# A change to a kernel

A Trainium2 kernel in raw Bass. Each change is traced through the code before it is run; then its result is given, and at the end why.

## The inputs

The reference program's inputs, by name, type and shape:

~~~text
x: float32 [1, 2048, 256]
ctx_2048: float32 [1, 1601, 512]
mask_S_fk1: float32 [2048]
mask_S_fk0: float32 [2048]
L0_xattn_Wq: float32 [256, 1024]
L0_xattn_Wk: float32 [512, 1024]
L0_xattn_Wv: float32 [512, 1024]
L0_xattn_Wo: float32 [1024, 256]
L0_xattn_bo: float32 [256]
L0_xattn_token_indices_A: int32 [2]
L0_xattn_token_indices_B: int32 [2]
L1_xattn_wq: float32 [256, 256]
L1_xattn_wk: float32 [512, 64]
L1_xattn_wv: float32 [512, 64]
L1_xattn_wo: float32 [256, 256]
L1_xattn_norm_w: float32 [256]
L2_xattn_Wq: float32 [256, 1024]
L2_xattn_Wk: float32 [512, 1024]
L2_xattn_Wv: float32 [512, 1024]
L2_xattn_Wo: float32 [1024, 256]
L2_xattn_bo: float32 [256]
L2_xattn_token_indices_A: int32 [2]
L2_xattn_token_indices_B: int32 [2]
L3_xattn_Wq: float32 [256, 1024]
L3_xattn_Wk: float32 [512, 1024]
L3_xattn_Wv: float32 [512, 1024]
L3_xattn_Wo: float32 [1024, 256]
L3_xattn_bo: float32 [256]
L3_xattn_token_indices_A: int32 [2]
L3_xattn_token_indices_B: int32 [2]
~~~

## The kernel

This version passes the check below. Parts that the changes do not touch are left out, as marked.

~~~python
from contextlib import ExitStack
import numpy as np
import concourse.bass as bass
from concourse import mybir
from concourse.alu_op_type import AluOpType as ALU
F32 = mybir.dt.float32
F32R = mybir.dt.float32r
I32 = mybir.dt.int32
ACT = mybir.ActivationFunctionType
AX = mybir.AxisListType
P128 = 128
BIG, HEADS, D = 3, 16, 64
GROUPS, D1 = 4, 16
ROUNDS = HEADS // GROUPS
NQ, NK, C, CC = 2048, 1601, 256, 512
PAIRS = HEADS // 2
QT, KT = NQ // P128, -(-NK // P128)
KREST = NK - (KT - 1) * P128
KP = NK + 1
KCH = [(0, 402), (402, 400), (802, 400), (1202, 400)]
TOK = 10
JQ = NQ // 512
CT, CCT = C // P128, CC // P128
NP = 6
STEPS = 2 * KT
UNITS = 2 * STEPS
SUNITS = QT * len(KCH)
SUPPRESS, SCALE, EPS = 20.0, 0.125, 1e-5
NROWS = 5
NONE = 4096
SCALE1 = D1 ** -0.5
QD = 32
MROW = 3 * QD + D1
GUNITS = KT * JQ
GSTEPS = range(1, KT - 1)
def s_units(step):
    first, steps = 2, STEPS - 2
    if step < first:
        return range(0)
    a, b = step - first, step - first + 1
    return range(a * SUNITS // steps, b * SUNITS // steps)
def adds(alone):
    owner = {}
    for u in range(UNITS):
        t, jj = u // 2 % KT, u % 2
        if t > 0:
            owner[u] = "dve" if jj == 1 and t >= 2 and (alone or t % 2 == 0) else "pool"
    at = {u: UNITS if u == max(v for v in owner if owner[v] == e) else u + 1 for u, e in owner.items()}
    return owner, at
def g_s_units(t):
    if t not in GSTEPS:
        return []
    a = t - GSTEPS.start
    return list(range(a * SUNITS // len(GSTEPS), (a + 1) * SUNITS // len(GSTEPS)))
def number(eng, v):
    return v if isinstance(v, int) else eng.snap(v)
def words(ap):
    return ap.bitcast(F32)
def rows_of(t):
    return KREST if t == KT - 1 else P128
class Pair:
    def __init__(self, eng, n, start, ahead=()):
        self.eng, self.n, self.start, self.made = eng, n, start, {}
        self.ahead = {(m, c): number(eng, n * m + c) for m, c in ahead}
    def wait(self, sem, per_pair, plus):
        plus += self.start.get(sem.name, 0)
        if (per_pair, plus) in self.ahead:
            self.eng.wait_ge(sem, self.ahead[per_pair, plus])
            return
        if per_pair not in self.made:
            self.made[per_pair] = number(self.eng, self.n * per_pair)
        self.eng.wait_ge(sem, self.made[per_pair] + plus)
def attention_layers(nc, a):
    with ExitStack() as ctx:
        def sb(name, shape, dt=F32):
            return ctx.enter_context(nc.sbuf_tensor(name, shape, dt))
        start = {}
        def sem(name):
            return ctx.enter_context(nc.semaphore(name))
        def from_one(name):
            start[name] = 1
            return sem(name)
# ... lines 83 to 91 left out
        rawK = sb("rawK", [128, KP])
        rawQ = sb("rawQ", [128, NQ])
        rawV = sb("rawV", [128, NK])
        V = sb("V", [128, KT, 128])
        Q1 = [sb(f"Q1_{b}", [128, NQ], F32R) for b in range(2)]
        Q2 = [sb(f"Q2_{b}", [128, NQ], F32R) for b in range(2)]
        K1 = [sb(f"K1_{b}", [128, KP], F32R) for b in range(2)]
        K2 = [sb(f"K2_{b}", [128, KP], F32R) for b in range(2)]
        KS = [sb(f"KS_{b}", [128, KP], F32R) for b in range(2)]
        P = sb("P", [128, NP, 512])
        acc = sb("acc", [128, 2, 2, 512])
        Oraw = sb("Oraw", [128, 2, 512])
        R = sb("R", [128, 512])
# ... lines 105 to 114 left out
        KG = [K1[0], K1[1], K2[0], K2[1]]
# ... lines 116 to 121 left out
        PG = [P[:, i, :] for i in range(NP)] + [acc[:, i // 2, i % 2, :] for i in range(3)]
        Z = acc[:, 1, 1, :]
        ST = [ctx.enter_context(nc.psum_tensor(f"ST{i}", [128, 512], F32)) for i in range(4)]
        SS = [ctx.enter_context(nc.psum_tensor(f"SS{i}", [128, 512], F32)) for i in range(2)]
        OB = ctx.enter_context(nc.psum_tensor("OB", [128, 512], F32))
        ZB = ctx.enter_context(nc.psum_tensor("ZB", [128, 512], F32))
        GB = [SS[0], SS[1], OB, ZB]
        GS = [SS[0], SS[1], ZB]
# ... lines 130 to 146 left out
        pe_kq = sem("pe_kq")
        act_kq = sem("act_kq")
        pe_v = sem("pe_v")
        act_vraw = sem("act_vraw")
        pe_vt = sem("pe_vt")
        act_v = sem("act_v")
        pe_o = from_one("pe_o")
        dve_x = from_one("dve_x")
        act_hi = sem("act_hi")
        dve_lo = sem("dve_lo")
        pe_s = sem("pe_s")
        dve_s = from_one("dve_s")
        dve_m = from_one("dve_m")
        pe_m = sem("pe_m")
        dve_mrow = from_one("dve_mrow")
        d_m = sem("d_m")
        pe_st = from_one("pe_st")
        act_p = sem("act_p")
        pool_acc = from_one("pool_acc")
        dve_acc = from_one("dve_acc")
        acc_sem = {"pool": pool_acc, "dve": dve_acc}
        pe_pv = from_one("pe_pv")
        act_o = from_one("act_o")
# ... lines 170 to 194 left out
        gpool_on = sem("gpool_on")
        def add_unit(eng, name, pr, g, u, alone):
            owner, at = adds(alone)
            if owner.get(u) != name:
# ... lines 199 to 205 left out
            else:
                pr.wait(acc_sem[owner[u - 2]], 2 * UNITS, g * UNITS + at[u - 2])
                eng.tensor_tensor(out, out, P[0:rows_of(t), u % NP, :], ALU.add).then_inc(done, raised)
        def wait_added(pr, g, u, alone):
            owner, at = adds(alone)
            u = u + 2 if u // 2 % KT == 0 else u
            pr.wait(acc_sem[owner[u]], 2 * UNITS, g * UNITS + at[u])
        block = ctx.enter_context(nc.Block())
        x_land = [rawQ[:, :].rearrange("p (t c) -> p t c", c=C), On[:, :].rearrange("p (t c) -> p t c", c=C)]
        ctx_land = [P[:, i, :] for i in range(6)] + [acc[:, i // 2, i % 2, :] for i in range(4)] \
            + [Oraw[:, i, :] for i in range(2)] + [R[0:KREST, :]]
        XH = QT // 2
        x_out = xq[:, :, :].rearrange("p a b -> p (a b)").rearrange("p (t c) -> p t c", c=C)
        @block.sync
        def _(sp):
# ... lines 221 to 235 left out
            for b in range(2):
                o = 64 * (1 - b)
                for r in range(4):
                    sp.dma_start(words(Q2[b][o + 1 + r:o + 2 + r, :]), words(Q1[r % 2][r // 2:r // 2 + 1, :])).then_inc(d_biasrow, 16)
            sp.wait_ge(d_biasrow, 128)
            def load_kq(n):
                sp.dma_start(wk[:, :, :], a["wk"][n, :, :, :]).then_inc(d_wkq, 16)
                sp.dma_start(wq[:, :, :], a["wq"][n, :, :, :]).then_inc(d_wkq, 16)
            def max_row(b, pr, g):
                pr.wait(dve_mrow, 2, g + 1)
                o = 64 * (1 - b)
                sp.dma_start(words(Q2[b][o:o + 1, :]).rearrange("o (t p) -> o t p", p=128), words(mrow[:, :])).then_inc(d_m, 16)
            def pair(l, p, last):
                n = number(sp, l * PAIRS + p)
                n1, n2 = number(sp, n + 1), number(sp, n + 2)
                pr = Pair(sp, n, start, [(2, 3), (8, 9)] + ([] if last else [(8, 16), (2, 4), (4, 8)]))
                max_row(1, pr, 1)
                if not last:
                    pr.wait(pe_kq, 8, 16)
                    load_kq(n2)
                    max_row(0, pr, 2)
                    pr.wait(pe_v, 4, 8)
                    sp.dma_start(wv[:, :, :], a["wv"][n2, :, :, :]).then_inc(d_wv, 16)
                pr.wait(pe_o, 8, 8)
                sp.dma_start(wo[:, :], a["wo"][n1, :, :]).then_inc(d_wo, 16)
            def big_layer(l):
                n0 = number(sp, l * PAIRS)
                n1 = number(sp, n0 + 1)
                written, rows_made = number(sp, l * (8 * PAIRS) + 1), number(sp, l * TOK + TOK)
                pr = Pair(sp, n0, start, [(8, 8), (4, 4), (2, 2)])
                sp.wait_ge(pe_o, written)
                sp.dma_start(rawK[0:NROWS, :], a["key"][:, :]).then_inc(d_layer, 16)
                sp.dma_start(tok_i[:, :], a["tok"][l, :, :]).then_inc(d_layer, 16)
                sp.dma_start(bo[:, :], a["bo"][l, :, :]).then_inc(d_layer, 16)
                sp.wait_ge(dve_tok, rows_made)
                for b in range(2):
                    o = 64 * (1 - b)
                    sp.dma_start(words(K2[b][o:o + NROWS, :]), words(K1[1][0:NROWS, :])).then_inc(d_ext, 16)
                    sp.dma_start(words(KS[b][o + 1:o + NROWS, :]), words(K1[1][1:NROWS, :])).then_inc(d_ext, 16)
                pr.wait(pe_kq, 8, 8)
                load_kq(n1)
                pr.wait(pe_v, 4, 4)
                sp.dma_start(wv[:, :, :], a["wv"][n1, :, :, :]).then_inc(d_wv, 16)
                max_row(0, pr, 0)
                with sp.Fori(0, PAIRS - 1) as p:
                    pair(l, p, False)
                pair(l, PAIRS - 1, True)
            def stack(to, hi, lo, order, done):
                for i, part in enumerate(order):
                    rows = QD if i < 3 else D1
                    src = (hi, lo)[part]
                    sp.dma_start(words(to[i * QD:i * QD + rows, :]), src[0:rows, :]).then_inc(done, 16)
            def group_q(pr, h):
                g = h % GROUPS
                if g == 0:
                    pr.wait(gdve_q, 4, 4 * (h // GROUPS + 1))
                elif h >= 2:
                    pr.wait(gpe_st, GROUPS * GUNITS, (h - 1) * GUNITS)
                q = slice(g * QD, g * QD + QD)
                stack(Q1[h % 2], words(Q4hi[q, :]), words(Q4lo[q, :]), (0, 1, 0, 1), gd_q)
            def group_max(pr, h):
                pr.wait(gdve_mrow, GROUPS, h + 1)
                sp.dma_start(words(Q1[h % 2][MROW:MROW + 1, :]).rearrange("o (t p) -> o t p", p=128),
                             words(mrow[:, :])).then_inc(gd_m, 16)
            def group_layer():
                sp.wait_ge(dve_x, 8 * PAIRS + 1)
# ... lines 302 to 308 left out
                for g in range(GROUPS):
                    k = slice(g * QD, g * QD + QD)
                    stack(KG[g], words(K4hi[k, :]), words(K4lo[k, :]), (0, 0, 1, 1), gd_k)
                pr = Pair(sp, 0, start)
# ... lines 313 to 333 left out
                sp.wait_ge(pool_clear, 3)
                sp.dma_start(words(Q2[0][64 + 1:64 + NROWS, :]), words(Q2[1][1:NROWS, :])).then_inc(gd_bias, 16)
                sp.wait_ge(gd_bias, 16)
            big_layer(0)
# ... lines 338 to 350 left out
        def _(gp):
# ... lines 352 to 359 left out
            def pair(n, last):
                pr = Pair(gp, n, start)
                for g in range(2):
                    for u in range(UNITS):
                        add_unit(gp, "pool", pr, g, u, last and g == 1)
            def big_layer(l):
                with gp.Fori(0, PAIRS - 1) as p:
                    pair(number(gp, l * PAIRS + p), False)
                pair(number(gp, l * PAIRS + PAIRS - 1), True)
            def group_divide(pr, h):
                g = h % GROUPS
                pr.wait(gdve_r, GROUPS, h + 1)
                if g == 0 and h > 0:
                    pr.wait(gpe_o, 8, 8 * (h // GROUPS))
                for j in range(JQ):
                    q = slice(j * QD, j * QD + QD)
                    gp.tensor_tensor(On[g * QD:g * QD + QD, j * 512:(j + 1) * 512], Oraw[q, h % 2, :], R[q, :],
                                     ALU.mult).then_inc(gpool_on, 1)
            big_layer(0)
            gp.wait_ge(dve_x, 8 * PAIRS + 1)
            for k in KG:
                gp.memset(words(k[3 * QD:4 * QD, :]), 1.0).then_inc(pool_ones, 1)
            gp.wait_ge(pool_ones, GROUPS)
            gp.memset(V[:, :, :].rearrange("p t (g d) -> p (t g) d", g=GROUPS)[:, :, D1:QD], 1.0).then_inc(pool_ones, 1)
# ... lines 384 to 392 left out
            for m, o in ((Q2[0], 64), (K2[0], 64), (K2[1], 0)):
                gp.memset(words(m[o:o + 64, :]), 0.0).then_inc(pool_clear, 1)
            with gp.Fori(0, BIG - 1) as l:
                big_layer(gp.snap(l + 1))
        @block.tensor
        def _(pe):
# ... lines 399 to 418 left out
            NSET = QT // 2 + KT + 1
            def project_kq(pr, n, first_waits):
                pr.wait(d_wkq, 32, 32 * (n + 1))
                for i in range(8):
# ... lines 423 to 425 left out
                    else:
                        pr.wait(act_kq, 8, 8 * n + i - 3)
                    b = ST[i % 4]
                    if i < 4:
                        o, w = KCH[i]
                        for ct in range(CCT):
                            last = pe.matmul(b[:, 0:w], wk[:, ct, :], ctxT[:, ct, o:o + w],
                                             start=ct == 0, stop=ct == CCT - 1)
                    else:
                        j = i - 4
                        for ct in range(CT):
# ... lines 437 to 441 left out
            def project_v(pr, n, first_waits):
                pr.wait(d_wv, 16, 16 * (n + 1))
                for i, (o, w) in enumerate(KCH):
                    first_waits(i)
                    w = min(w, NK - o)
                    for ct in range(CCT):
                        last = pe.matmul(ST[i][:, 0:w], wv[:, ct, :], ctxT[:, ct, o:o + w],
                                         start=ct == 0, stop=ct == CCT - 1)
                    last.then_inc(pe_v, 1)
            def transpose_v(pr, n):
                pr.wait(act_vraw, 4, 4 * (n + 1))
                for i in range(4):
                    for t in range(4 * i, min(4 * i + 4, KT)):
                        k, c = rows_of(t), t - 4 * i
                        last = pe.transpose(ST[i][0:k, c * 128:(c + 1) * 128], rawV[:, t * 128:t * 128 + k], ident[:, :])
                    last.then_inc(pe_vt, 1)
            def s_tile(pr, g, i):
                b = g % 2
                if i == 0:
                    pr.wait(act_hi, 10, 5 * (g + 1))
                    pr.wait(dve_mrow, 2, g)
                    pr.wait(dve_s, 2 * SUNITS, g * SUNITS)
                if i >= 2:
                    pr.wait(dve_s, 2 * SUNITS, g * SUNITS + i - 1)
                qt, (o, w) = i // len(KCH), KCH[i % len(KCH)]
                pe.matmul(SS[i % 2][:, 0:w], Q2[b][:, qt * 128:(qt + 1) * 128], KS[b][:, o:o + w],
                          start=True, stop=True).then_inc(pe_s, 1)
            def transpose_max(pr, g):
                pr.wait(dve_m, 2, g + 1)
                pe.transpose(SS[0][0:QT, 0:128], negm[:, :], ident[:, :]).then_inc(pe_m, 1)
            def sums(pr, g, c2, alone=False):
                for jj in range(2):
                    wait_added(pr, g, (c2 + 1) * 2 * KT - 2 + jj, alone)
                pr.wait(dve_r, 4, 2 * g + c2)
                for jj in range(2):
                    last = pe.matmul(ZB[64 * jj:64 * jj + 64, :], ones[:, 0:64], acc[:, c2, jj, :],
                                     start=True, stop=True)
                last.then_inc(pe_z, 1)
            def attend(pr, g, first_waits, other):
                b = g % 2
                def scores(s, jj):
                    c2, t = s // KT, s % KT
                    k, u, j = rows_of(t), 2 * s + jj, 2 * c2 + jj
                    if u >= 4:
                        pr.wait(act_p, 2 * UNITS, g * UNITS + u - 3)
                    bank = ST[u % 4][0:k, :]
                    pe.matmul(bank, K1[b][:, t * 128:t * 128 + k], Q1[b][:, j * 512:(j + 1) * 512],
                              start=True, stop=False)
                    pe.matmul(bank, K2[b][:, t * 128:t * 128 + k], Q2[b][:, j * 512:(j + 1) * 512],
                              start=False, stop=True).then_inc(pe_st, 1)
                def s_next(tiles, last=False):
                    for i in tiles if last else tiles[:1]:
                        s_tile(pr, other, i)
                    return tiles[1:]
                first_waits()
                pr.wait(act_hi, 10, 5 * (g + 1))
                pr.wait(dve_lo, 4, 2 * (g + 1))
                pr.wait(d_m, 32, 16 * (g + 1))
                for jj in range(2):
                    scores(0, jj)
                for s in range(STEPS):
                    c2, t = s // KT, s % KT
                    k = rows_of(t)
                    tiles = [] if other is None else list(s_units(s))
                    for jj in range(2):
                        if s + 1 < STEPS:
                            scores(s + 1, jj)
                        tiles = s_next(tiles)
                    pr.wait(act_p, 2 * UNITS, g * UNITS + 2 * s + 2)
                    if t == 0:
                        pr.wait(act_o, 4, 2 * g + c2)
                    for jj in range(2):
                        last = pe.matmul(OB[64 * jj:64 * jj + 64, :], V[0:k, t, 64 * b:64 * b + 64],
                                         P[0:k, (2 * s + jj) % NP, :], start=t == 0, stop=t == KT - 1)
                    last.then_inc(pe_pv, 1)
                    s_next(tiles, last=True)
                    if s == KT + 3:
                        sums(pr, g, 0, other is None)
            def output(pr, first_waits):
                pr.wait(d_wo, 16, 16)
                pr.wait(dve_on, 8, 8)
                for i in range(CT * JQ):
                    ct, j = i // JQ, i % JQ
                    if i == 0:
                        first_waits()
                    if i >= 4:
                        pr.wait(dve_x, 8, i - 3)
                    pe.matmul(ST[i % 4][:, :], wo[:, ct * 128:(ct + 1) * 128], On[:, j * 512:(j + 1) * 512],
                              start=True, stop=True).then_inc(pe_o, 1)
            def pair(l, p, last):
                pr = Pair(pe, number(pe, l * PAIRS + p), start)
                def before_a():
                    pr.wait(dve_x, 8, 0)
                    pr.wait(act_v, 4, 4)
                attend(pr, 0, before_a, 1)
                if last:
                    transpose_max(pr, 1)
                    sums(pr, 0, 1)
                else:
                    kq = project_kq(pr, 1, lambda: pr.wait(act_p, 2 * UNITS, UNITS))
                    next(kq)
                    transpose_max(pr, 1)
                    sums(pr, 0, 1)
                    for _ in kq:
                        pass
                attend(pr, 1, lambda: pr.wait(act_kq, 8, 8 if last else 16), None if last else 2)
                if last:
                    sums(pr, 1, 1, True)
                    output(pr, lambda: pr.wait(act_p, 2 * UNITS, 2 * UNITS))
                else:
                    project_v(pr, 1, lambda i: pr.wait(act_p, 2 * UNITS, 2 * UNITS) if i == 0 else None)
                    transpose_max(pr, 2)
                    sums(pr, 1, 1)
                    transpose_v(pr, 1)
                    output(pr, lambda: pr.wait(act_v, 4, 8))
            def big_layer(l):
                pe.wait_ge(act_set, NSET)
                pe.wait_ge(dve_x, number(pe, l * (8 * PAIRS) + 1))
                pr = Pair(pe, number(pe, l * PAIRS), start)
                kq = project_kq(pr, 0, lambda: None)
                next(kq)
                pe.wait_ge(dve_xq, number(pe, l + 1))
                for _ in kq:
                    pass
                project_v(pr, 0, lambda i: pr.wait(act_kq, 8, 5 + i))
                transpose_v(pr, 0)
                pe.wait_ge(d_ext, number(pe, l * 64 + 64))
                for i in range(SUNITS):
                    s_tile(pr, 0, i)
                transpose_max(pr, 0)
                with pe.Fori(0, PAIRS - 1) as p:
                    pair(l, p, False)
                pair(l, PAIRS - 1, True)
            def group_project(pr, rnd):
                pr.wait(gd_wq, 16, 16 * (rnd + 1))
                for j in range(JQ):
                    for ct in range(CT):
                        last = pe.matmul(ST[j][:, :], gwq[:, ct, :], xq[:, ct, j * 512:(j + 1) * 512],
                                         start=ct == 0, stop=ct == CT - 1)
                    last.then_inc(gpe_q, 1)
# ... lines 582 to 595 left out
            def group_transpose_max(pr, h):
                pr.wait(gdve_m, GROUPS, h + 1)
                pe.transpose(SS[0][0:QT, 0:128], negm[:, :], ident[:, :]).then_inc(gpe_m, 1)
            def group_sums(pr, h):
                pr.wait(gact_o, GROUPS, h + 1)
                if h > 0:
                    pr.wait(gact_z, GROUPS, h)
                pe.matmul(ZB[:, :], sel[:, :], Oraw[:, h % 2, :], start=True, stop=True).then_inc(gpe_z, 1)
            def group_attend(pr, h, other):
                g = h % GROUPS
                def scores(t, j):
                    k = rows_of(t)
                    if t > 0:
                        pr.wait(gact_p, GROUPS * GUNITS, h * GUNITS + JQ * (t - 1) + j + 1)
                    pe.matmul(ST[j][0:k, :], KG[g][0:MROW + 1, t * 128:t * 128 + k],
                              Q1[h % 2][0:MROW + 1, j * 512:(j + 1) * 512], start=True, stop=True).then_inc(gpe_st, 1)
                pr.wait(gd_m, GROUPS * 16, 16 * (h + 1))
                for j in range(JQ):
# ... lines 614 to 637 left out
            def group_output(pr):
                pr.wait(gd_wo, 16, 16)
                pr.wait(gpool_on, 4 * GROUPS, 4 * GROUPS)
                for i in range(CT * JQ):
                    ct, j = i // JQ, i % JQ
                    if i >= 4:
                        pr.wait(gdve_x, 8, i - 3)
                    pe.matmul(ST[i % 4][:, :], gwo[:, ct * 128:(ct + 1) * 128], On[:, j * 512:(j + 1) * 512],
                              start=True, stop=True).then_inc(gpe_o, 1)
                pr.wait(gdve_x, 8, 8)
            def all_p(pr, h):
                pr.wait(gact_p, GROUPS * GUNITS, (h + 1) * GUNITS)
# ... lines 650 to 716 left out
        def _(act):
            act.sem_inc(act_o, 1)
            def copy(out, in_):
                return act.activation(out, in_, ACT.Copy)
            for i in range(QT // 2):
                act.wait_ge(pe_set, i + 1)
                copy(xacc[:, :, 2 * i * 128:(2 * i + 2) * 128].rearrange("p c (t q) -> p c t q", t=2),
                     ST[i % 4][:, :].rearrange("p (t c q) -> p c t q", t=2, c=2)).then_inc(act_set, 1)
            for t in range(KT):
                i = QT // 2 + t
                k = rows_of(t)
                act.wait_ge(pe_set, i + 1)
                copy(ctxT[:, :, t * 128:t * 128 + k],
                     ST[i % 4][:, :].rearrange("p (c k) -> p c k", c=CCT)[:, :, 0:k]).then_inc(act_set, 1)
            copy(ctxT[:, :, NK:KP], ST[(QT // 2 + KT - 1) % 4][:, :].rearrange("p (c k) -> p c k", c=CCT)
                 [:, :, KREST - 1:KREST]).then_inc(act_set, 1)
            def raw_kq(pr, n, which):
                for i in which:
                    pr.wait(pe_kq, 8, 8 * n + i + 1)
                    if i < 4:
                        o, w = KCH[i]
                        copy(rawK[:, o:o + w], ST[i % 4][:, 0:w]).then_inc(act_kq, 1)
                    else:
                        copy(rawQ[:, (i - 4) * 512:(i - 3) * 512], ST[i % 4][:, :]).then_inc(act_kq, 1)
            def hi_k(pr, n, g):
                b = g % 2
                own, other = slice(64 * b, 64 * b + 64), slice(64 * (1 - b), 64 * (1 - b) + 64)
                pr.wait(act_kq, 8, 8 * n + 4)
                for out in (K1[b][own, :], K1[b][other, :], KS[b][own, :]):
                    copy(out, rawK[own, :]).then_inc(act_hi, 1)
            def hi_q(pr, n, g):
                b = g % 2
                own = slice(64 * b, 64 * b + 64)
                pr.wait(act_kq, 8, 8 * n + 8)
                for out in (Q1[b][own, :], Q2[b][own, :]):
                    copy(out, rawQ[own, :]).then_inc(act_hi, 1)
            def raw_v(pr, n):
                for i, (o, w) in enumerate(KCH):
                    w = min(w, NK - o)
                    pr.wait(pe_v, 4, 4 * n + i + 1)
                    copy(rawV[:, o:o + w], ST[i][:, 0:w]).then_inc(act_vraw, 1)
            def tiles_v(pr, n):
                for i in range(4):
                    pr.wait(pe_vt, 4, 4 * n + i + 1)
                    c = min(4, KT - 4 * i)
                    k = rows_of(4 * i + c - 1)
                    copy(V[0:k, 4 * i:4 * i + c, :], ST[i][0:k, 0:c * 128].rearrange("k (t d) -> k t d", d=128))\
                        .then_inc(act_v, 1)
            def take_o(pr, g, c2):
                pr.wait(pe_pv, 2 * STEPS, g * STEPS + (c2 + 1) * KT)
                pr.wait(dve_on, 8, 4 * g)
                copy(Oraw[:, c2, :], OB[:, :]).then_inc(act_o, 1)
            def attend(pr, g, alone):
                for s in range(STEPS):
                    k = rows_of(s % KT)
                    for jj in range(2):
                        u = 2 * s + jj
                        pr.wait(pe_st, 2 * UNITS, g * UNITS + u + 1)
                        v = u - NP
                        if v >= 0:
                            pr.wait(pe_pv, 2 * STEPS, g * STEPS + v // 2 + 1)
                            wait_added(pr, g, v, alone)
                        elif u == 0:
                            pr.wait(pe_pv, 2 * STEPS, g * STEPS)
                            for done in (pool_acc, dve_acc):
                                pr.wait(done, 2 * UNITS, g * UNITS)
                        act.activation(P[0:k, u % NP, :], ST[u % 4][0:k, :], ACT.Exp, scale=SCALE).then_inc(act_p, 1)
                    if s == KT:
                        take_o(pr, g, 0)
                take_o(pr, g, 1)
            def pair(l, p, last):
                pr = Pair(act, number(act, l * PAIRS + p), start)
                attend(pr, 0, False)
                if not last:
                    pr.wait(dve_lo, 4, 4)
                    raw_kq(pr, 1, range(0, 4))
                    pr.wait(pe_st, 2 * UNITS, UNITS)
                    hi_k(pr, 1, 2)
                    raw_kq(pr, 1, range(4, 8))
                    hi_q(pr, 1, 2)
                attend(pr, 1, last)
                if not last:
                    pr.wait(pe_st, 2 * UNITS, 2 * UNITS)
                    hi_k(pr, 1, 3)
                    raw_v(pr, 1)
                    hi_q(pr, 1, 3)
                    tiles_v(pr, 1)
            def big_layer(l):
                act.wait_ge(act_set, QT // 2 + KT + 1)
                act.wait_ge(dve_x, number(act, l * (8 * PAIRS) + 1))
                pr = Pair(act, number(act, l * PAIRS), start)
                act.wait_ge(dve_tok, number(act, l * TOK + TOK))
                raw_kq(pr, 0, range(0, 4))
                act.wait_ge(d_ext, number(act, l * 64 + 64))
                hi_k(pr, 0, 0)
                raw_kq(pr, 0, range(4, 8))
                hi_q(pr, 0, 0)
                raw_v(pr, 0)
                tiles_v(pr, 0)
                hi_k(pr, 0, 1)
                hi_q(pr, 0, 1)
                with act.Fori(0, PAIRS - 1) as p:
                    pair(l, p, False)
                pair(l, PAIRS - 1, True)
            def group_hi(pr, rnd):
                for j in range(JQ):
                    pr.wait(gpe_q, 4, 4 * rnd + j + 1)
                    if rnd > 0 and j == 0:
                        pr.wait(gd_q, GROUPS * 64, GROUPS * 64)
                    copy(Q4hi[:, j * 512:(j + 1) * 512], ST[j][:, :]).then_inc(gact_q, 1)
            def group_take_z(pr, h):
                pr.wait(gpe_z, GROUPS, h + 1)
                if h > 0:
                    pr.wait(gdve_r, GROUPS, h)
                copy(Z, ZB[:, :]).then_inc(gact_z, 1)
            def group_attend(pr, h):
                for t in range(KT):
                    k = rows_of(t)
                    for j in range(JQ):
                        u = JQ * t + j
                        pr.wait(gpe_st, GROUPS * GUNITS, h * GUNITS + u + 1)
                        if u >= len(PG) or h > 0:
                            v = max(u - len(PG), -1) + 1
                            pr.wait(gpe_pv, GROUPS * KT, h * KT + -(-v // JQ))
                        act.activation(PG[u % len(PG)][0:k, :], ST[j][0:k, :], ACT.Exp, scale=SCALE1)\
                            .then_inc(gact_p, 1)
                        if u == JQ and h > 0:
                            group_take_z(pr, h - 1)
                pr.wait(gpe_pv, GROUPS * KT, (h + 1) * KT)
                if h > 1:
                    pr.wait(gpool_on, 4 * GROUPS, 4 * (h - 1))
                elif h == 1:
                    pr.wait(gpe_z, GROUPS, 1)
                copy(Oraw[:, h % 2, :], OB[:, :]).then_inc(gact_o, 1)
            def group_layer():
                act.wait_ge(dve_x, 8 * PAIRS + 1)
# ... lines 853 to 859 left out
                for i, (o, w) in enumerate(KCH):
                    act.wait_ge(gpe_k, i + 1)
                    copy(K4hi[:, o:o + w], ST[i][:, 0:w]).then_inc(gact_k, 1)
                for i, (o, w) in enumerate(KCH):
                    w = min(w, NK - o)
                    act.wait_ge(gpe_v, i + 1)
                    copy(rawV[:, o:o + w], GB[i][:, 0:w]).then_inc(gact_vraw, 1)
                for i in range(4):
                    act.wait_ge(gpe_vt, i + 1)
# ... lines 869 to 896 left out
        def _(dve):
            for s in (dve_s, dve_mrow, dve_r, dve_x, dve_on, dve_m, dve_acc):
                dve.sem_inc(s, 1)
            for b in range(2):
                o = 64 * (1 - b)
                for m in (Q2[b], K2[b], KS[b]):
                    dve.memset(words(m[o:o + 64, :]), 0.0).then_inc(dve_zero, 1)
            dve.wait_ge(d_m, 16)
            m = xq[0:2, 0, :]
            dve.tensor_scalar(m, m, -1.0, 1.0, ALU.mult, ALU.add).then_inc(dve_set, 1)
            dve.wait_ge(dve_set, 1)
            dve.tensor_scalar(m, m, -SUPPRESS / SCALE, None, ALU.mult).then_inc(dve_bias, 1)
            dve.wait_ge(dve_bias, 1)
            dve.tensor_copy(Q1[0][0:2, :], m).then_inc(dve_bias, 1)
            dve.wait_ge(dve_bias, 2)
            dve.tensor_tensor(Q1[1][0:2, :], m, Q1[0][0:2, :], ALU.subtract).then_inc(dve_bias, 1)
            dve.wait_ge(pool_set, 4)
            dve.tensor_scalar(first_row[:, :], tok[:, 7:8].bitcast(I32), 0.0, None, ALU.is_equal).then_inc(dve_set, 1)
            dve.wait_ge(d_biasrow, 128)
            def lo_parts(pr, g):
                b = g % 2
                own, other = slice(64 * b, 64 * b + 64), slice(64 * (1 - b), 64 * (1 - b) + 64)
                pr.wait(act_hi, 10, 5 * (g + 1))
                dve.tensor_tensor(K2[b][own, :], rawK[own, :], K1[b][own, :], ALU.subtract).then_inc(dve_lo, 1)
                dve.tensor_tensor(Q1[b][other, :], rawQ[own, :], Q1[b][own, :], ALU.subtract).then_inc(dve_lo, 1)
            def s_max(pr, g, i):
                w = KCH[i % len(KCH)][1]
                if i == 0:
                    pr.wait(dve_m, 2, g)
                pr.wait(pe_s, 2 * SUNITS, g * SUNITS + i + 1)
                dve.tensor_reduce(mpart[:, i // len(KCH), i % len(KCH):i % len(KCH) + 1], SS[i % 2][:, 0:w],
                                  AX.X, ALU.max).then_inc(dve_s, 1)
            def head_max(pr, g):
                pr.wait(dve_s, 2 * SUNITS, (g + 1) * SUNITS)
                dve.tensor_reduce(negm[:, :], mpart[:, :, :], AX.X, ALU.max, negate=True).then_inc(dve_m, 1)
            def max_row(pr, g):
                pr.wait(pe_m, 2, g + 1)
                pr.wait(d_m, 32, 16 * g)
                dve.tensor_copy(mrow[:, :], SS[0][0:QT, 0:128]).then_inc(dve_mrow, 1)
            def reciprocals(pr, g, c2, piece):
                q = slice(piece * 128, piece * 128 + 128)
                if piece == 0:
                    pr.wait(dve_on, 8, 4 * g + 2 * c2)
                    pr.wait(pe_z, 4, 2 * g + c2 + 1)
                ins = dve.reciprocal(R[:, q], ZB[:, q])
                if piece == 3:
                    ins.then_inc(dve_r, 1)
            def divide(pr, g, c2):
                b = g % 2
                pr.wait(dve_r, 4, 2 * g + c2 + 1)
                pr.wait(act_o, 4, 2 * g + c2 + 1)
                if g == 0 and c2 == 0:
                    pr.wait(pe_o, 8, 0)
                for jj in range(2):
                    j, r = 2 * c2 + jj, slice(64 * jj, 64 * jj + 64)
                    dve.tensor_tensor(On[64 * b:64 * b + 64, j * 512:(j + 1) * 512], Oraw[r, c2, :], R[r, :],
                                      ALU.mult).then_inc(dve_on, 1)
            def normalise(pr, g, c2):
                for piece in range(4):
                    reciprocals(pr, g, c2, piece)
                divide(pr, g, c2)
            def attend(pr, g, other):
                for s in range(STEPS):
                    if other is not None:
                        for i in s_units(s):
                            s_max(pr, other, i)
                    for u in (2 * s, 2 * s + 1):
                        add_unit(dve, "dve", pr, g, u, other is None)
                    if KT + 4 <= s < KT + 8:
                        reciprocals(pr, g, 0, s - KT - 4)
                    if s == KT + 8:
                        divide(pr, g, 0)
            def add_output(pr):
                for i in range(CT * JQ):
                    ct, j = i // JQ, i % JQ
                    pr.wait(pe_o, 8, i + 1)
                    x = xacc[:, ct, j * 512:(j + 1) * 512]
                    dve.tensor_tensor(x, ST[i % 4][:, :], x, ALU.add).then_inc(dve_x, 1)
            def pair(l, p, last):
                pr = Pair(dve, number(dve, l * PAIRS + p), start)
                attend(pr, 0, 1)
                head_max(pr, 1)
                max_row(pr, 1)
                normalise(pr, 0, 1)
                if not last:
                    lo_parts(pr, 2)
                attend(pr, 1, None if last else 2)
                if not last:
                    head_max(pr, 2)
                    max_row(pr, 2)
                normalise(pr, 1, 1)
                if not last:
                    lo_parts(pr, 3)
                add_output(pr)
            dve.wait_ge(act_set, QT // 2 + KT + 1)
            def big_layer(l):
                dve.wait_ge(d_layer, number(dve, l * 48 + 48))
                steps = number(dve, l * TOK)
                def link(ins, k):
                    ins.then_inc(dve_tok, 1)
                    dve.wait_ge(dve_tok, steps + k)
                key, hit, hit2 = rawK[0:NROWS, :], rawQ[0:NROWS, 0:KP], On[0:NROWS, 0:KP]
                link(dve.tensor_copy(tok[:, 0:4], tok_i[:, :]), 1)
                link(dve.tensor_scalar(R[0:NROWS, 0:4], tok[:, 0:4], 0.0, float(NK), ALU.is_lt, ALU.mult), 2)
                link(dve.tensor_tensor(tok[:, 0:4], tok[:, 0:4], R[0:NROWS, 0:4], ALU.add), 3)
                link(dve.tensor_scalar(hit, key, tok[:, 2:3], None, ALU.is_equal), 4)
                link(dve.scalar_tensor_tensor(hit, key, tok[:, 3:4], hit, ALU.is_equal, ALU.max), 5)
                link(dve.tensor_scalar(hit, hit, -1.0, 1.0, ALU.mult, ALU.add), 6)
                link(dve.tensor_scalar(hit2, key, tok[:, 0:1], None, ALU.is_equal), 7)
                link(dve.scalar_tensor_tensor(hit2, key, tok[:, 1:2], hit2, ALU.is_equal, ALU.max), 8)
                link(dve.tensor_tensor(hit2, hit2, hit, ALU.mult), 9)
                link(dve.tensor_scalar(K1[1][0:NROWS, :], hit2, first_row[:, 0:1], None, ALU.add), TOK)
                dve.tensor_copy(xq[:, :, :], xacc[:, :, :]).then_inc(dve_xq, 1)
                dve.wait_ge(dve_xq, number(dve, l + 1))
                for ct in range(CT):
                    last = dve.tensor_scalar(xacc[:, ct, :], xacc[:, ct, :], bo[:, ct:ct + 1], None, ALU.add)
                last.then_inc(dve_bo, 1)
                dve.wait_ge(dve_bo, number(dve, l + 1))
                pr = Pair(dve, number(dve, l * PAIRS), start)
                lo_parts(pr, 0)
                for i in range(SUNITS):
                    s_max(pr, 0, i)
                head_max(pr, 0)
                max_row(pr, 0)
                lo_parts(pr, 1)
                with dve.Fori(0, PAIRS - 1) as p:
                    pair(l, p, False)
                pair(l, PAIRS - 1, True)
            def group_lo(pr, rnd):
                for j in range(JQ):
                    q = slice(j * 512, (j + 1) * 512)
                    pr.wait(gact_q, 4, 4 * rnd + j + 1)
                    dve.tensor_tensor(Q4lo[:, q], ST[j][:, :], Q4hi[:, q], ALU.subtract).then_inc(gdve_q, 1)
            def group_s_max(pr, h, i):
                w = KCH[i % len(KCH)][1]
                if i == 0 and h > 0:
                    pr.wait(gdve_m, GROUPS, h)
                pr.wait(gpe_s, GROUPS * SUNITS, h * SUNITS + i + 1)
                dve.tensor_reduce(mpart[:, i // len(KCH), i % len(KCH):i % len(KCH) + 1], GS[i % len(GS)][:, 0:w],
                                  AX.X, ALU.max).then_inc(gdve_s, 1)
            def group_max(pr, h):
                pr.wait(gdve_s, GROUPS * SUNITS, (h + 1) * SUNITS)
                dve.tensor_reduce(negm[:, :], mpart[:, :, :], AX.X, ALU.max, negate=True).then_inc(gdve_m, 1)
                pr.wait(gpe_m, GROUPS, h + 1)
                if h > 0:
                    pr.wait(gd_m, 16 * GROUPS, 16 * h)
                dve.tensor_copy(mrow[:, :], SS[0][0:QT, 0:128]).then_inc(gdve_mrow, 1)
            def group_reciprocals(pr, h, piece):
                q = slice(piece * 128, piece * 128 + 128)
                if piece == 0:
                    pr.wait(gact_z, GROUPS, h + 1)
                    if h > 0:
                        pr.wait(gpool_on, 4 * GROUPS, 4 * h)
                ins = dve.reciprocal(R[:, q], Z[:, q])
                if piece == 3:
                    ins.then_inc(gdve_r, 1)
            def group_attend(pr, h, other):
                for t in range(KT):
                    for i in g_s_units(t) if other else []:
                        group_s_max(pr, h + 1, i)
                    if h > 0 and t < 4:
                        group_reciprocals(pr, h - 1, t)
                if other:
                    group_max(pr, h + 1)
            def group_add(pr):
                for i in range(CT * JQ):
                    ct, j = i // JQ, i % JQ
                    pr.wait(gpe_o, 8, i + 1)
                    x = xacc[:, ct, j * 512:(j + 1) * 512]
                    dve.tensor_tensor(x, ST[i % 4][:, :], x, ALU.add).then_inc(gdve_x, 1)
            def group_layer():
                for j in range(GROUPS):
                    dve.tensor_scalar(sel[:, j * QD:(j + 1) * QD], ones[:, 0:QD], ident[:, j * QD + D1:j * QD + D1 + 1],
                                      None, ALU.mult).then_inc(dve_sel, 1)
                for j in range(JQ):
                    dve.wait_ge(pe_sq, j + 1)
                    dve.tensor_scalar(rawQ[:, j * 512:(j + 1) * 512], GB[j][:, :], 1.0 / C, EPS, ALU.mult, ALU.add)\
                        .then_inc(dve_var, 1)
                for j in range(JQ):
                    q = slice(j * 512, (j + 1) * 512)
                    dve.wait_ge(dve_var, j + 1)
                    dve.reciprocal(On[:, q], rawQ[:, q]).then_inc(dve_inv, 1)
                    o, w = KCH[j]
                    dve.wait_ge(gact_k, j + 1)
                    dve.tensor_tensor(K4lo[:, o:o + w], ST[j][:, 0:w], K4hi[:, o:o + w], ALU.subtract).then_inc(gdve_k, 1)
                dve.wait_ge(act_rms, 1)
                dve.wait_ge(gd_load, 48)
# ... lines 1084 to 1115 left out
def kernel(**inp):
# ... lines 1117 to 1126 left out
    for l, k in enumerate(big):
# ... lines 1128 to 1132 left out
        A, B = np.asarray(inp[k + "token_indices_A"]), np.asarray(inp[k + "token_indices_B"])
# ... lines 1134 to 1136 left out
    def quadrants(w):
        out = np.zeros((w.shape[0], GROUPS, QD), f)
        out[:, :, :D1] = w
        return np.ascontiguousarray(out.reshape(-1, P128, GROUPS * QD).transpose(1, 0, 2))
# ... lines 1141 to 1144 left out
    def columns(w, n):
        w = w.reshape(BIG, n, P128, PAIRS, 2 * D).transpose(0, 3, 2, 1, 4).reshape(BIG * PAIRS, P128, n, 2 * D)
        return np.ascontiguousarray(np.concatenate([w, w[:1]]))
    def vectors(v):
        return np.ascontiguousarray(v.reshape(BIG, CT, P128).transpose(0, 2, 1))
    wo = wo.reshape(BIG * PAIRS, 2 * D, C)
    arrays = {
# ... lines 1152 to 1161 left out
        "key": np.tile(np.minimum(np.arange(KP), NK - 1).astype(f), (NROWS, 1)),
    }
    nc = bacc.Bacc("TRN2", target_bir_lowering=False, num_devices=1)
    aps = {k: nc.dram_tensor(f"in_{k}", v.shape, mybir.dt.from_np(v.dtype), kind="ExternalInput").ap()
           for k, v in arrays.items()}
    aps["out"] = nc.dram_tensor("out", (NQ, C), F32, kind="ExternalOutput").ap()
# ... lines 1168 to 1171 left out
~~~

## The check

Each version is built for the chip and then run in the instruction-level simulator with its race detector on. The run must end, and the outputs must be finite and agree with the reference within bounds. A version can fail by a data race, a semaphore race, a deadlock, NaN or inf, wrong values, a read of memory that it has not written, or a refusal by the build. The simulator fills memory that was never written with NaN and refuses most reads of bytes that still belong to an earlier tile.

## Change 1, to the kernel above

~~~diff
--- before.py
+++ after.py
@@ -44,7 +44,8 @@
     for u in range(UNITS):
         t, jj = u // 2 % KT, u % 2
         if t > 0:
-            owner[u] = "dve" if jj == 1 and t >= 2 and (alone or t % 2 == 0) else "pool"
+            busy = u > 2 * KT and 3 <= t <= 8
+            owner[u] = "dve" if jj == 1 and t >= 2 and (alone or t % 2 == 0 and not busy) else "pool"
     at = {u: UNITS if u == max(v for v in owner if owner[v] == e) else u + 1 for u, e in owner.items()}
     return owner, at
 def g_s_units(t):
@@ -153,6 +154,7 @@
         pe_o = from_one("pe_o")
         dve_x = from_one("dve_x")
         act_hi = sem("act_hi")
+        d_hi = [sem("d_hi_even"), sem("d_hi_odd")]
         dve_lo = sem("dve_lo")
         pe_s = sem("pe_s")
         dve_s = from_one("dve_s")
@@ -245,15 +247,25 @@
                 pr.wait(dve_mrow, 2, g + 1)
                 o = 64 * (1 - b)
                 sp.dma_start(words(Q2[b][o:o + 1, :]).rearrange("o (t p) -> o t p", p=128), words(mrow[:, :])).then_inc(d_m, 16)
+            def copy_hi(pr, g):
+                b = g % 2
+                own, other = slice(64 * b, 64 * b + 64), slice(64 * (1 - b), 64 * (1 - b) + 64)
+                pr.wait(act_hi, 4, 2 * g + 1)
+                sp.dma_start(words(KS[b][own, :]), words(K1[b][own, :])).then_inc(d_hi[b], 16)
+                sp.dma_start(words(K1[b][other, :]), words(K1[b][own, :])).then_inc(d_hi[b], 16)
+                pr.wait(act_hi, 4, 2 * g + 2)
+                sp.dma_start(words(Q2[b][own, :]), words(Q1[b][own, :])).then_inc(d_hi[b], 16)
             def pair(l, p, last):
                 n = number(sp, l * PAIRS + p)
                 n1, n2 = number(sp, n + 1), number(sp, n + 2)
                 pr = Pair(sp, n, start, [(2, 3), (8, 9)] + ([] if last else [(8, 16), (2, 4), (4, 8)]))
                 max_row(1, pr, 1)
                 if not last:
+                    copy_hi(pr, 2)
                     pr.wait(pe_kq, 8, 16)
                     load_kq(n2)
                     max_row(0, pr, 2)
+                    copy_hi(pr, 3)
                     pr.wait(pe_v, 4, 8)
                     sp.dma_start(wv[:, :, :], a["wv"][n2, :, :, :]).then_inc(d_wv, 16)
                 pr.wait(pe_o, 8, 8)
@@ -272,10 +284,12 @@
                     o = 64 * (1 - b)
                     sp.dma_start(words(K2[b][o:o + NROWS, :]), words(K1[1][0:NROWS, :])).then_inc(d_ext, 16)
                     sp.dma_start(words(KS[b][o + 1:o + NROWS, :]), words(K1[1][1:NROWS, :])).then_inc(d_ext, 16)
+                copy_hi(pr, 0)
                 pr.wait(pe_kq, 8, 8)
                 load_kq(n1)
                 pr.wait(pe_v, 4, 4)
                 sp.dma_start(wv[:, :, :], a["wv"][n1, :, :, :]).then_inc(d_wv, 16)
+                copy_hi(pr, 1)
                 max_row(0, pr, 0)
                 with sp.Fori(0, PAIRS - 1) as p:
                     pair(l, p, False)
@@ -458,7 +472,7 @@
             def s_tile(pr, g, i):
                 b = g % 2
                 if i == 0:
-                    pr.wait(act_hi, 10, 5 * (g + 1))
+                    pr.wait(d_hi[b], 48, 48 * (g // 2 + 1))
                     pr.wait(dve_mrow, 2, g)
                     pr.wait(dve_s, 2 * SUNITS, g * SUNITS)
                 if i >= 2:
@@ -494,8 +508,7 @@
                         s_tile(pr, other, i)
                     return tiles[1:]
                 first_waits()
-                pr.wait(act_hi, 10, 5 * (g + 1))
-                pr.wait(dve_lo, 4, 2 * (g + 1))
+                pr.wait(dve_lo, 16, 8 * (g + 1))
                 pr.wait(d_m, 32, 16 * (g + 1))
                 for jj in range(2):
                     scores(0, jj)
@@ -738,18 +751,9 @@
                         copy(rawK[:, o:o + w], ST[i % 4][:, 0:w]).then_inc(act_kq, 1)
                     else:
                         copy(rawQ[:, (i - 4) * 512:(i - 3) * 512], ST[i % 4][:, :]).then_inc(act_kq, 1)
-            def hi_k(pr, n, g):
-                b = g % 2
-                own, other = slice(64 * b, 64 * b + 64), slice(64 * (1 - b), 64 * (1 - b) + 64)
-                pr.wait(act_kq, 8, 8 * n + 4)
-                for out in (K1[b][own, :], K1[b][other, :], KS[b][own, :]):
-                    copy(out, rawK[own, :]).then_inc(act_hi, 1)
-            def hi_q(pr, n, g):
-                b = g % 2
-                own = slice(64 * b, 64 * b + 64)
-                pr.wait(act_kq, 8, 8 * n + 8)
-                for out in (Q1[b][own, :], Q2[b][own, :]):
-                    copy(out, rawQ[own, :]).then_inc(act_hi, 1)
+            def hi(pr, g, dst, raw):
+                own = slice(64 * (g % 2), 64 * (g % 2) + 64)
+                copy(dst[g % 2][own, :], raw[own, :]).then_inc(act_hi, 1)
             def raw_v(pr, n):
                 for i, (o, w) in enumerate(KCH):
                     w = min(w, NK - o)
@@ -788,18 +792,20 @@
                 pr = Pair(act, number(act, l * PAIRS + p), start)
                 attend(pr, 0, False)
                 if not last:
-                    pr.wait(dve_lo, 4, 4)
+                    pr.wait(dve_lo, 16, 16)
                     raw_kq(pr, 1, range(0, 4))
                     pr.wait(pe_st, 2 * UNITS, UNITS)
-                    hi_k(pr, 1, 2)
+                    pr.wait(act_kq, 8, 12)
+                    hi(pr, 2, K1, rawK)
                     raw_kq(pr, 1, range(4, 8))
-                    hi_q(pr, 1, 2)
+                    pr.wait(act_kq, 8, 16)
+                    hi(pr, 2, Q1, rawQ)
                 attend(pr, 1, last)
                 if not last:
                     pr.wait(pe_st, 2 * UNITS, 2 * UNITS)
-                    hi_k(pr, 1, 3)
+                    hi(pr, 3, K1, rawK)
                     raw_v(pr, 1)
-                    hi_q(pr, 1, 3)
+                    hi(pr, 3, Q1, rawQ)
                     tiles_v(pr, 1)
             def big_layer(l):
                 act.wait_ge(act_set, QT // 2 + KT + 1)
@@ -808,13 +814,15 @@
                 act.wait_ge(dve_tok, number(act, l * TOK + TOK))
                 raw_kq(pr, 0, range(0, 4))
                 act.wait_ge(d_ext, number(act, l * 64 + 64))
-                hi_k(pr, 0, 0)
+                pr.wait(act_kq, 8, 4)
+                hi(pr, 0, K1, rawK)
                 raw_kq(pr, 0, range(4, 8))
-                hi_q(pr, 0, 0)
+                pr.wait(act_kq, 8, 8)
+                hi(pr, 0, Q1, rawQ)
                 raw_v(pr, 0)
                 tiles_v(pr, 0)
-                hi_k(pr, 0, 1)
-                hi_q(pr, 0, 1)
+                hi(pr, 1, K1, rawK)
+                hi(pr, 1, Q1, rawQ)
                 with act.Fori(0, PAIRS - 1) as p:
                     pair(l, p, False)
                 pair(l, PAIRS - 1, True)
@@ -913,12 +921,17 @@
             dve.wait_ge(pool_set, 4)
             dve.tensor_scalar(first_row[:, :], tok[:, 7:8].bitcast(I32), 0.0, None, ALU.is_equal).then_inc(dve_set, 1)
             dve.wait_ge(d_biasrow, 128)
-            def lo_parts(pr, g):
+            def lo_part(pr, g, i):
                 b = g % 2
                 own, other = slice(64 * b, 64 * b + 64), slice(64 * (1 - b), 64 * (1 - b) + 64)
-                pr.wait(act_hi, 10, 5 * (g + 1))
-                dve.tensor_tensor(K2[b][own, :], rawK[own, :], K1[b][own, :], ALU.subtract).then_inc(dve_lo, 1)
-                dve.tensor_tensor(Q1[b][other, :], rawQ[own, :], Q1[b][own, :], ALU.subtract).then_inc(dve_lo, 1)
+                pr.wait(act_hi, 4, 2 * g + 1 + i // 4)
+                if i < 4:
+                    c = slice(KCH[i][0], sum(KCH[i]))
+                    ins = dve.tensor_tensor(K2[b][own, c], rawK[own, c], K1[b][own, c], ALU.subtract)
+                else:
+                    c = slice((i - 4) * 512, (i - 3) * 512)
+                    ins = dve.tensor_tensor(Q1[b][other, c], rawQ[own, c], Q1[b][own, c], ALU.subtract)
+                ins.then_inc(dve_lo, 1)
             def s_max(pr, g, i):
                 w = KCH[i % len(KCH)][1]
                 if i == 0:
@@ -957,6 +970,8 @@
                 divide(pr, g, c2)
             def attend(pr, g, other):
                 for s in range(STEPS):
+                    if other is not None and 4 <= s < 12:
+                        lo_part(pr, other, s - 4)
                     if other is not None:
                         for i in s_units(s):
                             s_max(pr, other, i)
@@ -978,15 +993,11 @@
                 head_max(pr, 1)
                 max_row(pr, 1)
                 normalise(pr, 0, 1)
-                if not last:
-                    lo_parts(pr, 2)
                 attend(pr, 1, None if last else 2)
                 if not last:
                     head_max(pr, 2)
                     max_row(pr, 2)
                 normalise(pr, 1, 1)
-                if not last:
-                    lo_parts(pr, 3)
                 add_output(pr)
             dve.wait_ge(act_set, QT // 2 + KT + 1)
             def big_layer(l):
@@ -1013,12 +1024,12 @@
                 last.then_inc(dve_bo, 1)
                 dve.wait_ge(dve_bo, number(dve, l + 1))
                 pr = Pair(dve, number(dve, l * PAIRS), start)
-                lo_parts(pr, 0)
+                for i in range(8):
+                    lo_part(pr, 0, i)
                 for i in range(SUNITS):
                     s_max(pr, 0, i)
                 head_max(pr, 0)
                 max_row(pr, 0)
-                lo_parts(pr, 1)
                 with dve.Fori(0, PAIRS - 1) as p:
                     pair(l, p, False)
                 pair(l, PAIRS - 1, True)
~~~

### Trace

1. Hunks in order.
   - `adds`: moves some jj=1 accumulations from DVE to Pool (P, acc, pool_acc, dve_acc).
   - Semaphores: adds the pair `d_hi`.
   - SP `copy_hi`: DMAs K1 own → KS own, K1 own → K1 other, Q1 own → Q2 own. It is called for heads 0 and 1 at layer start, and for 2 and 3 in every non-last pair.
   - PE `s_tile`: waits d_hi instead of act_hi. PE `attend`: drops act_hi and scales dve_lo to 16 per pair.
   - ACT: `hi` replaces `hi_k`/`hi_q`, two copies per head instead of five.
   - DVE: `lo_part` replaces `lo_parts`, eight pieces per head. Head 0 runs at layer start, the others inside `attend` at steps 4..11.

2. `adds`. KT=13, STEPS=26, UNITS=52. `busy` holds for u>26 and t 3..8, so only the second half is affected. For non-alone, u=35, 39 and 43 (t=4, 6, 8, jj=1) go to Pool. Precedence gives `alone or (t even and not busy)`, so alone is unchanged. The last DVE unit is still u=51 and the last Pool unit is still u=50, so both `at` values remain 52. Unit 35 waits for u=33 on pool_acc at 34, and unit 45 (t=9) waits for u=43 on pool_acc at 44. ACT reuses a P slot through `wait_added`, which reads the same owner table. The computation of `raised` is left out in add_unit; the verdict does not rest on it. Consecutive Pool units carry the explicit wait at the `u - 2` line, which the Trainium skill's GPSIMD page asks for only across cores but which also orders same-core data here.

3. act_hi counts. Layer start gives 4 (heads 0 and 1), and seven non-last pairs add 4 each: 32 = 4·8, matching `per_pair` 4 in the next layer. `pr.wait(act_hi, 4, 2 * g + 1)` for g=2 in pair n is 4n+5, the K1 copy of head 2. With i≥4 the DVE waits 4n+6, the Q1 copy. Head 3 is 4n+7 and 4n+8, which pair n+1 names as head 1: 4(n+1)+3 and +4 are 4n+7 and 4n+8 as well. These agree.

4. dve_lo counts. The start gives 8, each `attend(pr, 0, 1)` adds 8, and each non-last `attend(pr, 1, 2)` adds 8: 8+8·8+7·8=128=16·8. PE head 0 waits 16n+8 and head 1 waits 16n+16. ACT's `pr.wait(dve_lo, 16, 16)` is 16n+16, meaning lo parts of heads 0 and 1 are done before `raw_kq(pr, 1, range(0, 4))` overwrites rawK. Both raw buffers therefore outlive the postponed head 1 reads.

5. d_hi counts. Each head adds 48 to its parity: 48+7·48=384=48·8 per layer. `pr.wait(d_hi[b], 48, 48 * (g // 2 + 1))` gives 48n+48 for g=0 and 1, and 48n+96 for g=2. Could three DMAs on one semaphore fill a wait early? Each wait needs all 48 of its head. The next head of that parity cannot issue until act_hi, which follows pe_st of the head whose s_tile waited on d_hi. The full count therefore means all landed, as the Trainium skill's DMA page requires, and two heads never mix.

6. Does PE still have a wait for K1 other and Q2 own in `scores`? Head 1 scores come after s_tile(1) in `attend(pr, 0, before_a, 1)`, on the same queue. Head 2 becomes head 0 of the next pair after s_tile(2). Head 0 of a layer follows the loop of 64 s_tiles. K1 own and Q1 own are covered too, because dve_lo follows act_hi. The dropped act_hi wait in `attend` loses nothing.

7. Writes over old readers.
   - Head 2: ACT waits `pe_st` UNITS before `hi(pr, 2, K1, rawK)`. All head 0 scores and the older s_tile(0) matmuls are before that; the skill's TensorE page says matmuls complete in program order. SP then writes KS[0] and K1[0][64:128] after act_hi 4n+5, and Q2[0][0:64] after 4n+6.
   - Head 3: the same with 2·UNITS and the second buffers.
   - DVE `lo_part(pr, 2, i)` writes K2[0][own] and Q1[0][other] while PE works on the second buffers, and waits act_hi first.
   - DMA sources K1 own and Q1 own are rewritten by ACT two heads later, after PE waited on d_hi.

8. First and later layers. Head 1 `copy_hi` writes K1[1][0:64], whose first five rows feed the ext DMAs. ACT waits `d_ext` before any `hi`, so act_hi≥3 is after those reads. In the next layer the DVE writes K1[1][0:5] after d_layer, which SP issues after pe_o of the whole earlier layer; PE had waited on the last d_hi[1]. SP's write of rawK[0:5] has the same pe_o chain behind the last DVE lo_part, since PE waited dve_lo 16n+16. The bias rows Q1[1][0:2] are read before `d_biasrow` 128, and DVE waits for that before lo_part.

9. Removed act_kq waits. `hi(pr, 3, K1, rawK)` has no wait of its own, but `pr.wait(act_kq, 8, 16)` stands earlier on ACT. At layer start `pr.wait(act_kq, 8, 8)` covers both head 1 copies.

10. Deadlock, SP order in a pair: max_row(1), copy_hi(2), pe_kq 16, load_kq, max_row(2), copy_hi(3). copy_hi(2) needs ACT's Q copy, hence PE's project_kq(1), whose weights were loaded one pair earlier. PE then enters attend(1) and meets d_hi[0] at step 2. SP passes copy_hi(2) without needing attend(1), so no circle forms. copy_hi(3) needs ACT after raw_v, hence project_v(1) with weights already loaded, and max_row(2) only needs DVE past attend(1). DVE at step 4 of attend(0) needs act_hi 4n+3, which ACT raised before its own attend(0). Layer start: copy_hi(1) needs tiles_v, hence transpose_v, which PE issues before s_tile; max_row(0) follows.

11. `Pair.ahead`. act_hi with (4, 8) in copy_hi(3) hits the value n·4+8, and (4, 4) at layer start hits n·4+4. Both are right because act_hi has no start offset. SP gains one made value (n·4); PE exchanges multiplier 10 for 48. No printed limit suggests a shortage.

12. Operands. KCH slices run 0..402..802..1202..1602=KP, and the Q slices cover 2048. Both SBUF inputs of each subtract start at `own`, the same quadrant, avoiding the VectorE hang. The DMAs are 64 rows of equal shape, bitcast to F32 on both sides as the printed ext DMAs are, with no cast. Every byte of K1 other, KS own and Q2 own is produced by a full-width copy before use; the DVE memsets touch other partitions.

13. Weighing: no count, overwrite or order was found broken. The riskiest new access is the DMA write of K1[b][other], read by scores without a nearby wait; `pr.wait(d_hi[b], 48, 48 * (g // 2 + 1))` in the earlier s_tile closes it. Remaining doubt lies in the left-out increment arithmetic of add_unit and in registers. The forecast is that the version passes.

Verdict before the run: it passes the check (chance of passing: 87 in 100).

### Result

The version passed the check.

## Why change 1 passed

A near version failed with a semaphore race:

~~~text
SemaphoreRace: SP (I-94) increments semaphore 128:d_hi from 48 to 64 and is not ordered after PE (I-2211)'s wait for it >= 48, which can be met by SP (I-84) (incremented it to 16), SP (I-85) (incremented it to 32), SP (I-87) (incremented it to 48) and also by SP (I-85) (incremented it to 32), SP (I-87) (incremented it to 48) and this update: on hardware the wait may pass after either.
~~~

From that version to this one:

~~~diff
--- before.py
+++ after.py
@@ -155,5 +155,5 @@
         dve_x = from_one("dve_x")
         act_hi = sem("act_hi")
-        d_hi = sem("d_hi")
+        d_hi = [sem("d_hi_even"), sem("d_hi_odd")]
         dve_lo = sem("dve_lo")
         pe_s = sem("pe_s")
@@ -252,8 +252,8 @@
                 own, other = slice(64 * b, 64 * b + 64), slice(64 * (1 - b), 64 * (1 - b) + 64)
                 pr.wait(act_hi, 4, 2 * g + 1)
-                sp.dma_start(words(KS[b][own, :]), words(K1[b][own, :])).then_inc(d_hi, 16)
-                sp.dma_start(words(K1[b][other, :]), words(K1[b][own, :])).then_inc(d_hi, 16)
+                sp.dma_start(words(KS[b][own, :]), words(K1[b][own, :])).then_inc(d_hi[b], 16)
+                sp.dma_start(words(K1[b][other, :]), words(K1[b][own, :])).then_inc(d_hi[b], 16)
                 pr.wait(act_hi, 4, 2 * g + 2)
-                sp.dma_start(words(Q2[b][own, :]), words(Q1[b][own, :])).then_inc(d_hi, 16)
+                sp.dma_start(words(Q2[b][own, :]), words(Q1[b][own, :])).then_inc(d_hi[b], 16)
             def pair(l, p, last):
                 n = number(sp, l * PAIRS + p)
@@ -473,5 +473,5 @@
                 b = g % 2
                 if i == 0:
-                    pr.wait(d_hi, 96, 48 * (g + 1))
+                    pr.wait(d_hi[b], 48, 48 * (g // 2 + 1))
                     pr.wait(dve_mrow, 2, g)
                     pr.wait(dve_s, 2 * SUNITS, g * SUNITS)
~~~

The change hands KS own, K1 other and Q2 own to three DMAs per head, and `s_tile` is the only place where PE waits for them. The weak point is the completion count. A wait proves that one head has landed only if each later head's raise of the same semaphore is ordered after the wait or after the increments that the wait counts.

The near version used one `d_hi` and `pr.wait(d_hi, 96, 48 * (g + 1))`. For head 0 that is >= 48, made by SP I-84, I-85 and I-87. The message names I-94, from 48 to 64. It is likely head 1's first copy, whose `pr.wait(act_hi, 4, 2 * g + 1)` does not depend on PE's wait. Its increment could stand in for one of head 0's.

With `d_hi[b]`, the next increments on the even semaphore are head 2's. They need act_hi 4n+5. ACT raises that only after `pr.wait(pe_st, 2 * UNITS, UNITS)`, hence after head 0's scores, which PE issues after the wait of 48n+48. The odd semaphore has the same guard through `pr.wait(pe_st, 2 * UNITS, 2 * UNITS)`.

The rule comes from the message, and the Trainium skill's DMA page agrees: engines finish independently, so two DMAs in flight on one semaphore can satisfy a wait early. Here each wait needs its head's whole 48.

On a chip. No chip run of this version is shown, and a pass in the simulator leaves that open.

The trace in hindsight. The forecast was right. Step 5 decided it: it asked whether three DMAs on one semaphore could fill a wait early, and closed this with the parity split and the act_hi and pe_st chain. That is the fault of the near version. One phrase of step 10 is too narrow: max_row(2) needs not only DVE past attend(1) but also PE's `transpose_max(pr, 2)`, through `pr.wait(pe_m, 2, g + 1)`; PE issues it after project_v(1), whose weights are already loaded, so no circle forms. The recount agrees: act_hi 4+7·4=32, dve_lo 8+64+56=128, d_hi 48·8=384 per layer, and units 35, 39 and 43 moved to Pool. Step 2 left `raised` in add_unit open, and step 11 left registers to "no printed limit". The result settles both as far as the build and simulator go.

To carry over. When copies move to DMAs that raise a shared semaphore, find for each wait the next DMA that can raise it and check that its issue depends on that wait having passed, or on the increments that the wait counts having landed. If it depends on neither, add such an order or split the semaphore by buffer, as here by parity.
